# A change to a kernel

A Trainium2 kernel in raw Bass. Each change is traced through the code before it is run; then its result is given, and at the end why.

## The inputs

The reference program's inputs, by name, type and shape:

~~~text
x: float32 [1, 512, 512]
ctx_1024: float32 [1, 8192, 512]
itok_BxS_0_4095: int32 [1, 512]
itok_BxS2_1_4095: int32 [1, 8192]
L0_xattn_W_q: float32 [512, 512]
L0_xattn_b_q: float32 [512]
L0_xattn_W_kv: float32 [512, 1024]
L0_xattn_b_kv: float32 [1024]
L0_xattn_W_o: float32 [512, 512]
L0_xattn_b_o: float32 [512]
L0_attn_w_qkv: float32 [512, 1536]
L0_attn_w_o: float32 [512, 512]
L0_attn_log_scale: float32 [16]
L0_ffn_router_w: float32 [32, 512]
L0_ffn_router_bias: float32 [32]
L0_ffn_gate_w: float32 [32, 128, 512]
L0_ffn_up_w: float32 [32, 128, 512]
L0_ffn_down_w: float32 [32, 512, 128]
L0_ffn_sgate_w: float32 [512, 512]
L0_ffn_sup_w: float32 [512, 512]
L0_ffn_sdown_w: float32 [512, 512]
~~~

## The kernel

This version passes the check below. Parts that the changes do not touch are left out, as marked.

~~~python
import math
from contextlib import ExitStack
import concourse.bass as bass
from concourse import mybir
F32 = mybir.dt.float32
F32R = mybir.dt.float32r
BF16 = mybir.dt.bfloat16
I32 = mybir.dt.int32
ALU = mybir.AluOpType
ACT = mybir.ActivationFunctionType
AX = mybir.AxisListType.X
T = 512
D = 512
NCH = 16
NE = 36
SCALE = 1.0 / math.sqrt(32.0)
EPS = 1e-5
MAGIC = 12582912.0
INV2PI = 0.15915494309189535
P2A = 6.28125
P2B = 0.0019353071795864769
PI_LOW = 3.1415925
HALF_PI = 1.5707963267948966
NEG = -1.0e30
HALVES = [(i + 16) % 32 for i in range(32)]
UNITS = [(c, u) for c in range(NCH - 2) for u in range(8)]
UNITS += [(NCH - 2 + v % 2, 4 * h + u) for h in range(2) for v in range(2) for u in range(4)]
UNIT = {cu: n for n, cu in enumerate(UNITS)}
SINES, COSINES, LAYER_NORM = 12, 24, 36
QUERY_LOW = 12 * 14
ROPE = {12 * 7 + 1: (0, 0), 12 * 7 + 2: (0, 1), 12 * 9: (0, 2), 12 * 10: (0, 3)}
ROTATE_Q = {12 * 8 + 1: 0, 12 * 8 + 2: 1, 12 * 9 + 1: 2, 12 * 10 + 1: 3}
KEY_HIGH = {12 * 8 + 4: (0, 0), 12 * 9 + 6: (0, 1), 12 * 11 + 4: (0, 2), 12 * 12 + 8: (0, 3)}
QUERY_HIGH = {12 * 8 + 7: 0, 12 * 9 + 9: 1, 12 * 11 + 7: 2, 12 * 12 + 11: 3}
Y_HIGH, Y_LOW, KEY_LOW, SCORES, MAXIMA = {}, {}, {}, {}, {}
def first_key(c):
    return 8 * c - (4 if c == NCH - 1 else 0)
# ... lines 38 to 48 left out
HALF_STEPS = 16 * NCH
def step_of(k):
    return k // 16, k % 16 // 4, k % 4 // 2, k % 2
KEYS_READY = {(c_, g_): slot_ + 6 for slot_, (c_, g_) in KEY_HIGH.items()}
slot_ = 12 * 15 - 5
for k_ in range(-1, HALF_STEPS):
# ... lines 55 to 57 left out
    if k_ == 16 * (NCH - 1) - 1:
        FIRST_KEYS = slot_ + 6
    if k_ >= 16 * (NCH - 1) and k_ % 4 == 3:
        MAXIMA[slot_ + 2] = k_ % 16 // 4
SECOND_KEYS = 12 * 8 * NCH + 2
UNIT_SLOTS = 12 * len(UNITS)
SLOTS = max(*SCORES, *MAXIMA, SECOND_KEYS) + 1
LAST_VALUES = min(s_ for s_ in SCORES if s_ >= UNIT_SLOTS)
EXP_TABLE, FIRST_STACK, ROWS_AT = 12 * 13 + 9, 12 * 24 + 7, 12 * 126 + 5
STEPS = 2 * 4 * 4 * NCH
VALUES, queue_, due_ = {}, [], 0
def on_pe(kt):
    return kt % 8 == 7
def pieces_of(z):
    kt = z % 64
    pieces = [(z, q, True) for q in ((None,) if kt in (0, 63) else range(2))]
    if on_pe(kt):
        pieces += [(z, q, False) for q in ((None,) if kt == 7 else range(2))]
    return pieces
def last_piece(piece):
    return piece == pieces_of(piece[0])[-1]
def value_tiles(pieces):
    return [z for z, q, own in pieces if own and q != 0]
for p_ in range(STEPS):
    VALUES[p_] = []
    if p_ % 2:
        queue_ += pieces_of(p_ // 2)
    if p_ % 3 == 2:
        due_ = min(due_ + 27, 34)
        while due_ >= 8 and len(queue_) > 3 + p_ % 2 and 2 * queue_[0][0] + 4 <= p_:
            VALUES[p_].append(queue_.pop(0))
            due_ -= 8 * (2 if VALUES[p_][-1][1] is None else 1)
VALUES_END = queue_
def sums_done(z):
    g, kt = z // 64, z % 64
    return 56 * g + kt - kt // 8 + (not on_pe(kt))
SLOTS_1 = 2048
PAIRS = 32
NXS = 4
NO = 4
BUFFERS = 13
SLOT = [n % BUFFERS for n in range(34)]
def transfers(n):
    return len(halves(n - 1)) if 16 < n < 33 else 2 if SLOT[n] == BUFFERS - 1 else 1
def landed(n):
    return sum(16 * transfers(k) for k in range(n + 1) if SLOT[k] == SLOT[n])
def experts(n):
    return 32 if n == 0 else 34 if n == 33 else 2 * (n - 1)
def halves(i):
    return range(2 if i < PAIRS - 1 else 1)
def build(nc, A, out):
    with ExitStack() as top:
        program(nc, A, out, top)
def program(nc, A, out, top):
    def sem(name):
        return top.enter_context(nc.semaphore(name))
    def stack():
        st = ExitStack()
        def sb(name, shape, dt=F32):
            return st.enter_context(nc.sbuf_tensor(name, shape, dt))
        return st, sb
    def load(queue, to, of):
        to, of = (a.bitcast(F32) if a.dtype == F32R else a for a in (to, of))
        return queue.dma_start(to, of)
    pe, act, dve, pool, sp = nc.tensor, nc.scalar, nc.vector, nc.gpsimd, nc.sync
    kscr = nc.dram_tensor("kscr", (4, NCH, 2, 128, 512), F32, kind="Internal").ap()
    vscr = nc.dram_tensor("vscr", (4, NCH, 128, 512), F32, kind="Internal").ap()
    cscr = nc.dram_tensor("cscr", (8, 2, 2, 16, 2, 512), F32, kind="Internal").ap()
    qscr = nc.dram_tensor("qscr", (4, 128, 4, 512), F32, kind="Internal").ap()
    xscr = nc.dram_tensor("xscr", (512, 512), F32, kind="Internal").ap()
    oscr = nc.dram_tensor("oscr", (2048, 512), F32, kind="Internal").ap()
    tscr = nc.dram_tensor("tscr", (2 * SLOTS_1, 1), I32, kind="Internal").ap()
    PS = top.enter_context(nc.psum_tensor("PS", [128, 8, 512], F32))
# ... lines 131 to 134 left out
    X = sbp("X", [128, 4, 512])
# ... lines 136 to 145 left out
    R = [sbr(f"R{i}", [128, 4, 512], F32R) for i in range(4)]
# ... lines 147 to 150 left out
    wide_2 = sbc("wide_2", [128, 5120])
# ... lines 152 to 162 left out
    first, sb1 = stack()
# ... lines 164 to 182 left out
    NB = 4 * NCH
# ... lines 184 to 204 left out
    def turned(c, g, step):
        return 4 * (4 * (c - 1) + g) + step
    def scored(k):
        return k + 2
    def last_b(c, g):
        return 16 * c + 4 * g + 3
    def free_keys(c):
        return UNIT[c, 7] + 1
    def values_of(c):
        return y if c == NCH - 2 else vo
    def unit_bank(n):
        return (6, 7, 4, 5)[n % 4] if n < 8 else 6 + n % 2
    def y_low_ready(engine, c):
        if c < 2:
            engine.wait_ge(yl_dve, c + 1)
        else:
            engine.wait_ge(yl_pool, c - 1)
    def split_product(o, lh, ll, rh, rl):
        for k in range(4):
            pe.matmul(o, lh(k), rh(k), start=k == 0, stop=False)
            pe.matmul(o, lh(k), rl(k), start=False, stop=False)
            last = pe.matmul(o, ll(k), rh(k), start=False, stop=k == 3)
        return last
# ... lines 228 to 241 left out
    def first_pe():
# ... lines 243 to 245 left out
        for i in range(3):
            pe.matmul(PS[:, i, :], cosv[0:9, 128 * (i // 2):128 * (i // 2) + 128],
                      posf[:, (i % 2) * 512:(i % 2) * 512 + 512], start=True, stop=True).then_inc(pos_spread, 1)
        for i in range(6):
            pe.matmul(PS[:, 7, 0:128], ident[:, :], ident[:, :], start=True, stop=True)
        for n, (c, u) in enumerate(UNITS):
# ... lines 252 to 276 left out
            for m in range(12):
# ... lines 278 to 289 left out
                if 12 * n + m == ROWS_AT:
                    pe.wait_ge(kv_taken, n)
                    maxima_rows(0)
        pe.wait_ge(kv_taken, len(UNITS) - 1)
        for slot in range(UNIT_SLOTS, SLOTS):
            first_scores(slot)
# ... lines 296 to 318 left out
    def maxima_rows(g):
        pe.wait_ge(nm_done, g + 1)
        if g:
            pe.wait_ge(row_done, g)
        for qt in range(4):
            last = pe.transpose(PS[0:4, 7, qt * 128:(qt + 1) * 128], nm[:, g:16:4, qt], ident[:, :])
        last.then_inc(rows_made, 1)
# ... lines 326 to 373 left out
    def take_values(n):
        c, u = UNITS[n]
        act.copy(values_of(c)[:, :, (u - 4) * 128:(u - 3) * 128],
                 PS[:, unit_bank(n), :].rearrange("p (g n) -> p g n", g=4)).then_inc(kv_taken, 1)
# ... lines 378 to 426 left out
    def act_rows(g):
        act.wait_ge(rows_made, g + 1)
        act.copy(nmT[32 * g:32 * g + 4, :], PS[0:4, 7, :]).then_inc(row_done, 1)
    def first_dve():
# ... lines 431 to 437 left out
        for g in range(4):
            cols = slice(g * 128, (g + 1) * 128)
            dve.wait_ge(w_high, g + 1)
            dve.tensor_tensor(Wl[:, :, cols], wk[:, :, cols], Wh[:, :, cols].bitcast(F32), ALU.subtract).then_inc(w_low, 1)
        dve.wait_ge(const_in, 32)
        for i in range(3):
            dve.wait_ge(pos_spread, i + 1)
            dve.tensor_scalar(ang[:, i * 512:(i + 1) * 512], PS[:, i, :], cst[:, 0:1], None, ALU.mult).then_inc(angles, 1)
        dve.wait_ge(angles, 3)
        dve.tensor_scalar(nn[:, :], ang[:, :], INV2PI, MAGIC, ALU.mult, ALU.add).then_inc(angles, 1)
        dve.wait_ge(angles, 4)
        dve.tensor_scalar(nn[:, :], nn[:, :], MAGIC, None, ALU.subtract).then_inc(angles, 1)
        dve.wait_ge(angles, 5)
        dve.scalar_tensor_tensor(ang[:, :], nn[:, :], -P2A, ang[:, :], ALU.mult, ALU.add).then_inc(angles, 1)
# ... lines 452 to 463 left out
        for n in range(len(UNITS)):
            if n == 7:
                for t in range(4):
                    cols = slice(t * 128, (t + 1) * 128)
                    dve.wait_ge(xT_high, t + 1)
                    dve.tensor_tensor(xl[:, :, cols], PS[:, t, :].rearrange("p (c n) -> p c n", c=4),
                                      xh[:, :, cols].bitcast(F32), ALU.subtract).then_inc(xT_low, 1)
            for m in range(12):
                first_dve_side(12 * n + m)
        for slot in range(UNIT_SLOTS, SLOTS):
            first_dve_side(slot)
    def first_dve_side(slot):
# ... lines 476 to 529 left out
        if slot in MAXIMA:
            g = MAXIMA[slot]
            dve.wait_ge(max_taken, last_b(NCH - 1, g) + 1)
            dve.tensor_reduce(nm[:, g:16:4, :], mpart[:, g:16:4, :, :], AX, ALU.max, negate=True).then_inc(nm_done, 1)
    def larger(k):
        c, g, qp, which = step_of(k)
        for j in range(2):
            for t in range(2):
                last = dve.tensor_tensor_reduce(
                    out=rel[k % 2][:, j, t, :], in0=PS[:, 2 * (k % 2) + j, 256 * t:256 * t + 256], in1=rel[k % 2][:, j, t, :],
                    scale=1.0, scalar=NEG, op0=ALU.add, op1=ALU.max,
                    accum_out=mpart[:, 4 * (2 * which + j) + g, 2 * qp + t, c:c + 1])
        return last
# ... lines 543 to 588 left out
    def load_y(c):
        load(sp, y[:, :, :], A["y"][c].rearrange("p (k n) -> p k n", k=4)).then_inc(y_in, 16)
    def load_cs(c):
        for r in range(0, 128, 32):
            load(sp, cs[c % 2][r:r + 32, :, :],
                 cscr[c // 2, c % 2].rearrange("s f t n -> (s f) t n")).then_inc(cs_in[c % 2], 16)
    def load_queries(g):
        for i, part in enumerate((0, 1, 0)):
            for j, to in enumerate((Wh, Wl)):
                load(sp, to[32 * i:32 * i + 32, :, :].rearrange("p a b -> p (a b)")
                     .rearrange("p (h g n) -> p h g n", h=2, g=4)[:, :, g, :],
                     qscr[part].rearrange("(j h p) g n -> p j h g n", j=2, h=2)[:, j, :, g, :]).then_inc(stack_in[g], 16)
    def load_rows(g):
        sp.wait_ge(row_done, g + 1)
        for j, to in enumerate((Wh, Wl)):
            load(sp, to[96:97, :, :].rearrange("p a b -> p (a b)")
                 .rearrange("p (h g n) -> p h g n", h=2, g=4)[:, :, g, :],
                 nmT[32 * g + 2 * j:32 * g + 2 * j + 2, :]).then_inc(stack_in[g], 16)
    def load_k(n):
        g, c, i = n // NCH, n % NCH, n % 3
        for row, part in ((0, 0), (32, 0), (64, 1)):
            load(sp, kp[i][row:row + 32, :, :],
                 kscr[g, c, part].rearrange("(h p) n -> p h n", h=4)).then_inc(k_in[i], 16)
    def load_v(n):
        load(sp, vt[n % 3], vscr[n // NCH, n % NCH].rearrange("p (j n) -> p j n", j=4)).then_inc(v_in[n % 3], 16)
# ... lines 614 to 692 left out
    P = [sb2(f"P{i}", [128, 4, 512]) for i in range(4)]
# ... lines 694 to 698 left out
    on = [sb2("on0", [128, 512]), o3]
    bo = sb2("bo", [128, 512])
    O, DEN = PS[:, 6, :], PS[:, 7, :]
# ... lines 702 to 708 left out
    def Qs(ix):
        if ix % 4 == 0:
            return first_stack[0:97, ix // 4, :]
        x_, o_ = (Wh, Wl)[ix // 8], ix % 8 * 512
        return x_[0:97, o_ // 1024, o_ % 1024:o_ % 1024 + 512]
    def scores_done(s):
        return 2 * s + 2
    def second_pe():
        pe.wait_ge(relued, HALF_STEPS)
        pe.wait_ge(consts, 1)
        for p in range(STEPS):
# ... lines 720 to 736 left out
            if p == 5:
                pe.wait_ge(kv_taken, len(UNITS))
            if p in (5, 7, 9):
                maxima_rows(p // 2 - 1)
# ... lines 741 to 750 left out
        cols = slice(0, 512) if q is None else slice(256 * q, 256 * q + 256)
# ... lines 752 to 770 left out
    def denominators(g):
        pe.wait_ge(summed, 56 * (g + 1))
        for i in range(2):
            for hd in range(4):
                ins = pe.matmul(PS[32 * hd:32 * hd + 32, 7, :], ones[:, :], acc[g % 2][i][:, hd, :],
                                start=False, stop=i == 1)
        ins.then_inc(den_made, 1)
# ... lines 778 to 806 left out
    def take_output(g):
        act.wait_ge(o_made, g + 1)
        if g > 1:
            act.wait_ge(oT_low, g - 1)
        act.copy(on[g % 2][:, :], O).then_inc(o_taken, 1)
    def split_output(g):
        act.wait_ge(o_scaled, 2 * g + 2)
        act.activation(R[0][:, g, :], on[g % 2][:, :], ACT.Identity, bias=cst[:, 16 + g:17 + g]).then_inc(oT_high, 1)
    def second_dve():
        dve.wait_ge(k_turned, turned(NCH - 1, 3, 4))
        for p in range(STEPS):
            if p % 2:
                add_up(p // 2)
            for z in value_tiles(VALUES[p]):
                if z >= 64 and z % 64 == 2:
                    scale_output(z // 64 - 1)
                if z >= 64 and z % 64 == 6:
                    low_output(z // 64 - 1)
# ... lines 825 to 842 left out
    def scale_output(g):
        o = on[g % 2]
        dve.wait_ge(den_made, g + 1)
        dve.reciprocal(rec[:, :], DEN).then_inc(o_scaled, 1)
        dve.wait_ge(o_scaled, 2 * g + 1)
        dve.wait_ge(o_taken, g + 1)
        dve.tensor_tensor(o[:, :], o[:, :], rec[:, :], ALU.mult).then_inc(o_scaled, 1)
    def low_output(g):
        dve.wait_ge(oT_high, g + 1)
        dve.scalar_tensor_tensor(R[1][:, g, :], on[g % 2][:, :], cst[:, 16 + g:17 + g], R[0][:, g, :].bitcast(F32),
                                 ALU.add, ALU.subtract).then_inc(oT_low, 1)
# ... lines 854 to 937 left out
    V2 = sbe("V2", [128, 4, 512])
# ... lines 939 to 954 left out
    PT = [sbq(f"PT{j}", [128, 4, 512 - 128 * j]) for j in range(4)]
# ... lines 956 to 970 left out
    w_lows, split3 = sem("w_lows"), sem("split3")
    pair_in = [sem(f"pair_in{i}") for i in range(BUFFERS)]
    slot_of = [first_pair[:, :], Wp[:, 0, :], Wp[:, 1, :], Wp[:, 2, :], wide[:, 9216:12288]]
    def load_pair(n):
        e = experts(n)
        load(sp, slot_of[SLOT[n]].rearrange("p (e n) -> p e n", e=2),
             A["w_e"][e:e + 2].rearrange("e p n -> p e n")).then_inc(pair_in[SLOT[n]], 16)
    ROWS = [slice(32 * hd, 32 * hd + 32) for hd in range(4)]
    TILES = (((3, 0),), ((2, 0),), ((1, 0), (0, 256)))
    def blocks(u, half):
        return [(qt, off, j) for qt, off in TILES[u % 3] for j in range(qt + 1)][2 * half:2 * half + 2]
    def turn_on_act(half, n):
        return half == 0 and n == 1
    SIDE, BY_ACT, BY_DVE, ON_ACT = {}, [], [], []
    def side_use(key, on_act):
        SIDE[key] = len(ON_ACT)
        ON_ACT.append(on_act)
        BY_ACT.append(sum(ON_ACT))
        BY_DVE.append(len(ON_ACT) - sum(ON_ACT))
    def side_turn(u, half):
        for n in range(len(blocks(u, half))):
            side_use(("turn", u, half, n), turn_on_act(half, n))
# ... lines 993 to 1010 left out
    def side_bank(k):
        return (1, 6, 0)[k % 3]
    def side_emptied(engine, k):
        if ON_ACT[k]:
            engine.wait_ge(side_act, BY_ACT[k])
        else:
            engine.wait_ge(side_dve, BY_DVE[k])
    def last_turn(u):
        return SIDE["turn", u, 1, len(blocks(u, 1)) - 1]
    def out_products(qt, o, parts, first, last):
        for k in parts:
            for i, (a_, b_) in enumerate(((0, 2), (0, 3), (1, 2))):
                ins = pe.matmul(o, R[a_][:, k, qt * 128:(qt + 1) * 128], R[b_][:, k, :],
                                start=first and k == parts[0] and i == 0, stop=last and k == parts[-1] and i == 2)
        return ins
    def keep_busy(n, x, spare):
        for _ in range(n):
            pe.matmul(PS[:, spare, :], x[:, 0, 0:128], x[:, 0, :], start=True, stop=True)
    def turn_input(nth, made):
        for t in range(4):
            pe.wait_ge(norms, 17 * nth + 14 + t)
            for c in range(4):
                ins = pe.transpose(PS[:, 4 + t, c * 128:(c + 1) * 128], xn2[:, t, c * 128:(c + 1) * 128], ident[:, :])
            ins.then_inc(made, 1)
    def third_pe():
# ... lines 1036 to 1040 left out
        for qt in range(3):
            out_products(qt, PS[:, qt, :], (3,), False, True).then_inc(outs, 1)
        out_products(3, PS[:, 3, :], (0, 1, 2, 3), True, True).then_inc(outs, 1)
        pe.wait_ge(early_high, 1)
        keep_busy(13, wh[0], 4)
# ... lines 1046 to 1070 left out
        pe.wait_ge(split3, 6)
        pe.wait_ge(w_lows, 16)
        pe.wait_ge(raised, 23)
        out_products(0, PS[:, 2, :], (0, 1, 2), True, False)
# ... lines 1075 to 1081 left out
        for qt in range(3):
            out_products(qt, PS[:, 2 + qt, :], (3,), False, True).then_inc(outs, 1)
        out_products(3, PS[:, 5, :], (0, 1, 2, 3), True, True).then_inc(outs, 1)
        keep_busy(13, R[3], 0)
        turn_input(1, xT2_made)
    def project(part, u):
        k_ = SIDE["project", part, u]
        if u == 0:
            pe.wait_ge(w_lows, 4 * part + 4)
        if k_ > 2:
            side_emptied(pe, k_ - 3)
        cols = slice(u * 128, (u + 1) * 128)
# ... lines 1094 to 1127 left out
    def turn_over(u, half):
        if half == 0:
            pe.wait_ge(raised, 2 * u + 2)
        for n, (qt, off, j) in enumerate(blocks(u, half)):
            k = SIDE["turn", u, half, n]
            side_emptied(pe, k - 3)
            for hd in range(4):
                ins = pe.transpose(PS[:, side_bank(k), 128 * hd:128 * hd + 128],
                                   P2[u % 3][:, hd, off + 128 * j:off + 128 * j + 128], ident[:, :])
            ins.then_inc(side_made, 1)
# ... lines 1138 to 1155 left out
    def split_high(made, high):
        for t in range(4):
            act.wait_ge(made, t + 1)
            act.copy(R[0][:, :, t * 128:(t + 1) * 128],
                     PS[:, 4 + t, :].rearrange("p (c n) -> p c n", c=4)).then_inc(high, 1)
# ... lines 1161 to 1210 left out
    def take_projection(part, u):
        k = SIDE["project", part, u]
        act.wait_ge(side_made, k + 1)
        if part == 0:
            act.mul(qk[0][:, u, :], PS[:, side_bank(k), :], SCALE).then_inc(side_act, 1)
        else:
            act.copy((qk[1] if part == 1 else V2)[:, u, :], PS[:, side_bank(k), :]).then_inc(side_act, 1)
    def raise_scores(u, hp):
        act.wait_ge(shifts, 2 * u + hp + 1)
        if u > 2 and hp == 0:
            act.wait_ge(side_made, last_turn(u - 3) + 1)
        for hd in (2 * hp, 2 * hp + 1):
            for qt, off in TILES[u % 3]:
                w = 128 * (qt + 1)
                c = 16 * (u // 3) + 4 * qt + hd
                ins = act.activation(P2[u % 3][:, hd, off:off + w], PS[:, 2 + hd, off:off + w], ACT.Exp,
                                     bias=nmx[:, c:c + 1], accum_out=den[:, c:c + 1])
        ins.then_inc(raised, 1)
    def turned_to(qt, j):
        return PT[j][:, :, 128 * (qt - j):128 * (qt - j) + 128]
    def take_turned(u):
        qt, off, j = blocks(u, 0)[1]
        k = SIDE["turn", u, 0, 1]
        act.wait_ge(side_made, k + 1)
        if u > 2:
            act.wait_ge(pv2_made, u // 3)
        act.copy(turned_to(qt, j), PS[:, side_bank(k), :].rearrange("p (h n) -> p h n", h=4)).then_inc(side_act, 1)
    def take_shares(g):
        k = SIDE["share", g]
        act.wait_ge(side_made, k + 1)
        if g > 1:
            act.wait_ge(at_done, g - 1)
        act.copy(rt[g % 2][:, :], PS[:, side_bank(k), :]).then_inc(side_act, 1)
# ... lines 1244 to 1257 left out
    def split_low(high, low):
        for t in range(4):
            cols = slice(t * 128, (t + 1) * 128)
            dve.wait_ge(high, t + 1)
            dve.tensor_tensor(R[1][:, :, cols], PS[:, 4 + t, :].rearrange("p (c n) -> p c n", c=4),
                              R[0][:, :, cols].bitcast(F32), ALU.subtract).then_inc(low, 1)
    def third_dve():
        dve.wait_ge(den_made, 4)
# ... lines 1266 to 1317 left out
    def shift(u, hp):
        dve.wait_ge(scored, 2 * u + hp + 1)
        for qt, off in TILES[u % 3]:
            w = 128 * (qt + 1)
            c = 16 * (u // 3) + 4 * qt + 2 * hp
            ins = dve.tensor_reduce(nmx[:, c:c + 2], PS[:, 2 + 2 * hp:4 + 2 * hp, off:off + w], AX, ALU.max, negate=True)
        ins.then_inc(shifts, 1)
    def empty_turned(u, half):
        for n, (qt, off, j) in enumerate(blocks(u, half)):
            if turn_on_act(half, n):
                continue
            k = SIDE["turn", u, half, n]
            dve.wait_ge(side_made, k + 1)
            if u > 2 and u % 3 == 0 and half == 0:
                dve.wait_ge(pv2_made, u // 3)
            dve.tensor_copy(turned_to(qt, j), PS[:, side_bank(k), :].rearrange("p (h n) -> p h n", h=4)).then_inc(side_dve, 1)
    def weighted(g):
# ... lines 1335 to 1344 left out
        if g == 0:
            dve.wait_ge(w_lows, 12)
        dve.tensor_tensor(at_[:, g, :], PS[:, 7, :], rt[g % 2][:, :], ALU.mult).then_inc(at_done, 1)
    def third_pool():
        pool.wait_ge(den_made, 4)
        pool.memset(ones_b[:, :], 1.0).then_inc(blank, 1)
        for i in range(2):
            pool.wait_ge(early_high, i + 1)
            for k in range(4):
                pool.tensor_tensor(wl[i][:, k, :], W0[i][:, k, :], wh[i][:, k, :].bitcast(F32), ALU.subtract).then_inc(w_lows, 1)
        pool.wait_ge(router_in, 80)
        pool.tensor_copy(tri_b[:, :], tri[:, :]).then_inc(blank, 1)
        pool.wait_ge(vw_high, 1)
        for k in range(4):
            pool.tensor_tensor(wl[2][:, k, :], at_[:, k, :], wh[2][:, k, :].bitcast(F32), ALU.subtract).then_inc(w_lows, 1)
        pool.wait_ge(side_made, SIDE["project", 2, 3] + 1)
        pool.wait_ge(qw_in, 48)
        for k in range(4):
            pool.tensor_copy(R[2][:, k, :], W0[0][:, k, :]).then_inc(wo2_high, 1)
            pool.wait_ge(wo2_high, k + 1)
            pool.tensor_tensor(R[3][:, k, :], W0[0][:, k, :], R[2][:, k, :].bitcast(F32), ALU.subtract).then_inc(w_lows, 1)
        for g in range(3):
            pool.wait_ge(at_done, g + 1)
# ... lines 1368 to 1370 left out
    def third_sp():
# ... lines 1372 to 1375 left out
        load(sp, rb[:, :], A["router_b"].to_broadcast([128, 32])).then_inc(router_in, 16)
        sp.wait_ge(w_lows, 4)
        load(sp, W0[0][:, :, :], A["w_o"].rearrange("(k p) n -> p k n", p=128)).then_inc(qw_in, 16)
        load(sp, rows[:, :], A["c_rows"].to_broadcast([128, 230])).then_inc(router_in, 16)
# ... lines 1380 to 1397 left out
    M = sbm("M", [128, 4, 32])
# ... lines 1399 to 1415 left out
    cmp_ = sbm("cmp", [128, 1024])
    steps = cmp_[:, 0:224].rearrange("p (e s) -> p e s", e=32)
    diag = cmp_[:, 0:256].rearrange("p (j m) -> p j m", j=2)
    wj = sbm("wj", [128, 4, 4])
    wsum = sbm("wsum", [128, 4])
    hs = [sbm(f"hs{i}", [128, 512]) for i in range(2)]
    in_pair = hs[1][:, :].rearrange("p (c n) -> p c n", c=16)
    sgs = sbm("sgs", [128, 512])
    xs = [sbm(f"xs{i}", [128, 512]) for i in range(NXS)]
    xsT = [sbm(f"xsT{i}", [128, 4, 128]) for i in range(4)]
    sg = [sbm(f"sg{i}", [128, 128]) for i in range(2)]
    h = [sbm(f"h{i}", [128, 128]) for i in range(3)]
    hT = [sbm(f"hT{i}", [128, 128]) for i in range(2)]
    O_ = sbm("O_", [128, NO, 512])
    O = [O_[:, i, :] for i in range(NO)]
    in_row = O_[:, :, :].rearrange("p i n -> p (i n)").rearrange("p (c n) -> p c n", c=16)
    Wq = sbm("Wq", [128, 3, 3072])
    slot_of += [wide[:, 3072 * i:3072 * (i + 1)] for i in range(2)]
    slot_of += [wide_2[:, 0:3072]]
    slot_of += [Wq[:, i, :] for i in range(3)]
    slot_of += [wide[:, 6144:9216]]
    last_buffer = [wide_2[:, 3072:4608], V2[:, :, :].rearrange("p t d -> p (t d)")[:, 0:1536]]
    G = plain.rearrange("p (t j d) -> p t j d", t=4, j=4)
    first_rows, gap_rows, tile_rows, step_rows = rows[:, 0:32], rows[:, 32:64], rows[:, 64:95], rows[:, 95:102]
    numbers = rows[:, 102:230]
    table = PS[:, 7, 256:256 + PAIRS]
    def weights(n, b):
        if SLOT[n] == BUFFERS - 1:
            return last_buffer[b]
        return slot_of[SLOT[n]][:, 1536 * b:1536 * (b + 1)]
    def gate_up(n, b, k):
        return weights(n, b)[:, 0:1024].rearrange("p (u k n) -> p u k n", u=2, k=4)[:, :, k, :]
    def load_of(i):
        return 1 + i
    def hidden_made(i):
        return 2 + i + 1
    def products_made(i):
        return 4 + i + 1
    SHARED_HIDDEN = (1, 2, 2 + PAIRS + 1, 2 + PAIRS + 2)
    SHARED_MADE = (2, 4, 4 + PAIRS + 2, 4 + PAIRS + 4)
    x_kept, x_out = sem("x_kept"), sem("x_out")
    xs_in = [sem(f"xs_in{i}") for i in range(NXS)]
    o_out = [sem(f"o_out{i}") for i in range(NO)]
    g_in = [sem(f"g_in{t}") for t in range(4)]
    g_half = sem("g_half")
    routed, ranks, shared_out = sem("routed"), sem("ranks"), sem("shared_out")
    table_made = sem("table_made")
    xs_turned, gu_made, h_turned, out_made = sem("xs_turned"), sem("gu_made"), sem("h_turned"), sem("out_made")
    exps_done, silu_done, o_done, diag_done = sem("exps_done"), sem("silu_done"), sem("o_done"), sem("diag_done")
    choice, shares4, listed = sem("choice"), sem("shares4"), sem("listed")
    xsT_done, h_made, hT_done, x_done = sem("xsT_done"), sem("h_made"), sem("hT_done"), sem("x_done")
    SHARED = ((4, 5), (2, 3), (6, 7), (4, 5))
    SHARED_IN = ((0, 0), (0, 1), (33, 0), (33, 1))
    def shared_products(e):
        pe.wait_ge(pair_in[SLOT[SHARED_IN[e][0]]], landed(SHARED_IN[e][0]))
        for i in range(2):
            for k in range(4):
                if e == 0 and i == 0 and k == 2:
                    rank_choices()
                if e == 1 and i == 1 and k == 1:
                    fill_table()
                ins = pe.matmul(PS[:, SHARED[e][i], :], weights(*SHARED_IN[e])[:, i * 512 + k * 128:i * 512 + (k + 1) * 128],
                                xT[:, k, :], start=k == 0, stop=k == 3)
            ins.then_inc(gu_made, 1)
    def shared_down(e):
        pe.wait_ge(h_made, e + 1)
        for t in range(4):
            if e == 0 and t == 2:
                pe.wait_ge(h_made, 2)
            ins = pe.matmul(PS[:, t, :], hs[e % 2][:, t * 128:(t + 1) * 128], weights(*SHARED_IN[e])[:, 1024:1536],
                            start=e == 0, stop=e == 1)
        ins.then_inc(shared_out, 1)
    def fill_table():
        pe.wait_ge(listed, 9)
        for n in range(16):
            ins = pe.matmul(table, in_row[:, n, :], in_pair[:, n, :], start=n == 0, stop=n == 15)
        ins.then_inc(table_made, 1)
    def last_parts():
        pe.wait_ge(xsT_done, PAIRS)
        shared_products(2)
        pe.wait_ge(h_made, hidden_made(PAIRS - 1))
        shared_products(3)
        pe.wait_ge(hT_done, PAIRS)
        pe.wait_ge(o_done, PAIRS)
        for e in (2, 3):
            pe.wait_ge(h_made, SHARED_HIDDEN[e])
            for t in range(4):
                ins = pe.matmul(PS[:, t, :], hs[e % 2][:, t * 128:(t + 1) * 128], weights(33, e - 2)[:, 1024:1536],
                                start=e == 2, stop=e == 3 and t < 3)
                if e == 3 and t < 3:
                    ins.then_inc(shared_out, 1)
        pe.wait_ge(diag_done, 2)
        pe.wait_ge(g_in[3], 16)
        for j in (2, 3):
            ins = pe.matmul(PS[:, 3, :], diag[:, j - 2, :], G[:, 3, j, :], start=False, stop=j == 3)
        ins.then_inc(shared_out, 1)
    def rank_choices():
        pe.wait_ge(choice, 14)
        pe.wait_ge(blank, 2)
        for to in range(4):
            for t in range(to + 1):
                pe.matmul(PS[:, 6, 32 * to:32 * to + 32], (tri_b if t == to else ones_b)[:, :], Mb[:, t, :],
                          start=t == 0, stop=t == to)
        for t in range(4):
            ins = pe.matmul(PS[:, 7, 128:160], ones_b[:, :], Mb[:, t, :], start=t == 0, stop=t == 3)
        ins.then_inc(ranks, 1)
    def turn_tokens(i):
        pe.wait_ge(xs_in[i % NXS], 16 * (i // NXS + 1))
        if i > 1:
            pe.wait_ge(xsT_done, i - 1)
        for k in range(4):
            ins = pe.transpose(PS[:, 6 + i % 2, k * 128:(k + 1) * 128], xs[i % NXS][:, k * 128:(k + 1) * 128], ident[:, :])
        ins.then_inc(xs_turned, 1)
    def pair_products(i):
        n = load_of(i)
        pe.wait_ge(xsT_done, i + 1)
        pe.wait_ge(pair_in[SLOT[n]], landed(n))
        if i > 1:
            pe.wait_ge(h_made, hidden_made(i - 2))
        for k in range(4):
            for b in halves(i):
                ins = pe.matmul(PS[64 * b:64 * b + 64, 4 + i % 2, 0:256], xsT[i % 4][:, k, 64 * b:64 * b + 64],
                                gate_up(n, b, k), start=k == 0, stop=k == 3)
        ins.then_inc(gu_made, 1)
    def turn_hidden(i):
        r = 64 * len(halves(i))
        pe.wait_ge(h_made, hidden_made(i))
        if i > 1:
            pe.wait_ge(hT_done, i - 1)
        else:
            pe.wait_ge(x_done, i + 1)
        pe.transpose(PS[:, i % 2, 0:r], h[i % 3][0:r, :], ident[0:r, 0:r]).then_inc(h_turned, 1)
    def pair_down(i):
        n = load_of(i)
        pe.wait_ge(hT_done, i + 1)
        if i > 1:
            pe.wait_ge(o_done, i - 1)
        else:
            pe.wait_ge(x_done, i + 3)
        for b in halves(i):
            ins = pe.matmul(PS[64 * b:64 * b + 64, 2 + i % 2, :], hT[i % 2][:, 64 * b:64 * b + 64],
                            weights(n, b)[:, 1024:1536], start=True, stop=True)
        ins.then_inc(out_made, 1)
    def fourth_pe():
        pe.wait_ge(router_in, 80)
        for t in range(4):
            pe.wait_ge((xT2_act, xT2_dve)[t % 2], t // 2 + 1)
            for k in range(4):
                ins = pe.matmul(PS[:, 1, 32 * t:32 * t + 32], xT[:, k, t * 128:(t + 1) * 128], rw[:, k, :],
                                start=k == 0, stop=k == 3)
        ins.then_inc(routed, 1)
        shared_products(0)
        shared_products(1)
        shared_down(0)
        turn_tokens(0)
        shared_down(1)
        turn_tokens(1)
        for i in range(0, PAIRS + 2, 2):
            older = [z for z in (i - 3, i - 2) if z >= 0]
            for z in older:
                turn_hidden(z)
            for z in (i + 2, i + 3):
                if z < PAIRS:
                    turn_tokens(z)
            for z in older:
                pair_down(z)
            for z in (i, i + 1):
                if z < PAIRS:
                    pair_products(z)
        turn_hidden(PAIRS - 1)
        pair_down(PAIRS - 1)
        last_parts()
    def fourth_act():
        act.wait_ge(norms, 34)
        load(act, xscr.rearrange("(t p) d -> p t d", p=128), xn2[:, :, :]).then_inc(x_kept, 16)
        act.wait_ge(choice, 15)
        for t in range(4):
            act.activation(exps[:, t, :], lg[:, t, :], ACT.Exp, bias=shift4[:, t:t + 1],
                           accum_out=total[:, t:t + 1]).then_inc(exps_done, 1)
        shared_silu(0)
        shared_silu(1)
        for i in range(0, PAIRS + 2, 2):
            for z in (i - 3, i - 2):
                if z >= 0:
                    keep_output(z)
            for z in (i, i + 1):
                if z < PAIRS:
                    silu(z)
        keep_output(PAIRS - 1)
        act.wait_ge(shares4, 12)
        for j in (2, 3):
            act.mul(diag[:, j - 2, :], ident[:, :], wj[:, 3, j:j + 1]).then_inc(diag_done, 1)
        shared_silu(2)
        shared_silu(3)
    def shared_silu(e):
        act.wait_ge(gu_made, SHARED_MADE[e] - 1)
        if e:
            act.wait_ge(h_made, SHARED_HIDDEN[e - 1])
        act.activation(sgs[:, :], PS[:, SHARED[e][0], :], ACT.Silu).then_inc(silu_done, 1)
    def silu(i):
        r = 64 * len(halves(i))
        act.wait_ge(gu_made, products_made(i))
        if i > 1:
            act.wait_ge(h_made, hidden_made(i - 2))
        act.activation(sg[i % 2][0:r, :], PS[0:r, 4 + i % 2, 0:128], ACT.Silu).then_inc(silu_done, 1)
    def keep_output(z):
        r = 64 * len(halves(z))
        act.wait_ge(out_made, z + 1)
        if z >= NO:
            act.wait_ge(o_out[z % NO], 16 * (z // NO))
        act.copy(O[z % NO][0:r, :], PS[0:r, 2 + z % 2, :]).then_inc(o_done, 1)
    def of_tokens(a):
        return a.rearrange("p (o e) -> p o e", o=1).to_broadcast([128, 4, 32])
    def choose():
# ... lines 1630 to 1644 left out
        dve.wait_ge(choice, 12)
        dve.tensor_scalar(Mb[:, :, :], M[:, :, :], -3.0e38, None, ALU.is_equal).then_inc(choice, 2)
        dve.tensor_scalar(shift4[:, :], m8[:, :, 0], -1.0, None, ALU.mult).then_inc(choice, 1)
    def give_slots():
        rank, count = PS[:, 6, 0:128].rearrange("p (t e) -> p t e", t=4), PS[:, 7, 128:160]
# ... lines 1650 to 1675 left out
    def list_slots():
        def spread(a, n):
            return a.rearrange("p (c o) -> p c o", o=1).to_broadcast([128, 16, n])
        def of_choices(a, n):
            return a.rearrange("p (o n) -> p o n", o=1).to_broadcast([128, 16, n])
        dve.wait_ge(choice, 33)
        dve.tensor_scalar(low[:, :, :], at_slot[:, :, :], 127, None, ALU.bitwise_and).then_inc(listed, 1)
        dve.tensor_scalar(at_slot[:, :, :], at_slot[:, :, :], 7, None, ALU.logical_shift_right).then_inc(listed, 1)
        dve.wait_ge(listed, 1)
        dve.tensor_copy(lowf[:, :], low[:, :, :].rearrange("p t j -> p (t j)")).then_inc(listed, 1)
# ... lines 1686 to 1694 left out
    def list_choices():
        dve.wait_ge(table_made, 1)
        dve.tensor_scalar(nobody[:, :], table, 0.0, float(1 << 20), ALU.is_equal, ALU.mult).then_inc(listed, 1)
        dve.wait_ge(listed, 10)
        dve.scalar_tensor_tensor(whose[:, :], table, -1.0, nobody[:, :], ALU.add, ALU.add).then_inc(listed, 1)
        dve.wait_ge(listed, 11)
        dve.tensor_scalar(whose_x[:, :], whose[:, :], 2, None, ALU.logical_shift_right).then_inc(listed, 1)
    def find_owners():
        c3 = cmp_[:, 0:992].rearrange("p (k e) -> p k e", e=32)
        dve.tensor_tensor(c3, tiles[1][:, 32:64].rearrange("p (o e) -> p o e", o=1).to_broadcast([128, 31, 32]),
                          tile_rows.rearrange("p (k o) -> p k o", o=1).to_broadcast([128, 31, 32]), ALU.is_le).then_inc(shares4, 1)
        dve.wait_ge(shares4, 1)
        dve.tensor_reduce(owner[:, :], c3, AX, ALU.add).then_inc(shares4, 1)
        dve.wait_ge(shares4, 2)
        dve.tensor_scalar(w_expert[:, :], owner[:, :], 31.0, None, ALU.min).then_inc(shares4, 1)
    def weigh_choices():
        c4 = cmp_[:, 0:512].rearrange("p (t j e) -> p t j e", t=4, j=4)
# ... lines 1712 to 1727 left out
        dve.wait_ge(shares4, 9)
        dve.tensor_scalar(wsum[:, :], wsum[:, :], 1e-12, None, ALU.max).then_inc(shares4, 1)
        dve.wait_ge(shares4, 10)
        dve.reciprocal(wsum[:, :], wsum[:, :]).then_inc(shares4, 1)
# ... lines 1732 to 1734 left out
    def shared_hidden(e):
        dve.wait_ge(silu_done, SHARED_HIDDEN[e])
        dve.wait_ge(gu_made, SHARED_MADE[e])
        if e > 1:
            dve.wait_ge(shared_out, e - 1)
        dve.tensor_tensor(hs[e % 2][:, :], sgs[:, :], PS[:, SHARED[e][1], :], ALU.mult).then_inc(h_made, 1)
    def empty_tokens(i):
        dve.wait_ge(xs_turned, i + 1)
        if i > 3:
            dve.wait_ge(gu_made, products_made(i - 4))
        dve.tensor_copy(xsT[i % 4][:, :, :], PS[:, 6 + i % 2, :].rearrange("p (k n) -> p k n", k=4)).then_inc(xsT_done, 1)
    def gate_hidden(i):
        r = 64 * len(halves(i))
        dve.wait_ge(silu_done, hidden_made(i))
        if i > 2:
            dve.wait_ge(h_turned, i - 2)
        dve.tensor_tensor(h[i % 3][0:r, :], sg[i % 2][0:r, :], PS[0:r, 4 + i % 2, 128:256],
                          ALU.mult).then_inc(h_made, 1)
    def keep_turned(z):
        r = 64 * len(halves(z))
        dve.wait_ge(h_turned, z + 1)
        if z > 1:
            dve.wait_ge(out_made, z - 1)
        dve.tensor_copy(hT[z % 2][:, 0:r], PS[:, z % 2, 0:r]).then_inc(hT_done, 1)
    def fourth_dve():
# ... lines 1760 to 1768 left out
        empty_tokens(1)
        dve.wait_ge(shared_out, 2)
        for t in range(4):
            dve.tensor_tensor(X[:, t, :], X[:, t, :], PS[:, t, :], ALU.add).then_inc(x_done, 1)
# ... lines 1773 to 1797 left out
        for t in range(4):
            dve.wait_ge(shared_out, 2 + t + 1)
            dve.wait_ge(x_done, 4 * t + 8 if t < 3 else 18)
            dve.tensor_tensor(X[:, t, :], X[:, t, :], PS[:, t, :], ALU.add).then_inc(x_done, 1)
    def fetch_tokens(i):
        if i >= NXS:
            pool.wait_ge(xs_turned, i - NXS + 1)
        pool.indirect_dma_start(xs[i % NXS][:, :], None, xscr, bass.IndirectOffsetOnAxis(ap=whose_x[:, i:i + 1], axis=0),
                                bounds_check=511, oob_is_err=False).then_inc(xs_in[i % NXS], 16)
    def store_outputs(i):
        r = 64 * len(halves(i))
        pool.wait_ge(o_done, i + 1)
        pool.indirect_dma_start(oscr, bass.IndirectOffsetOnAxis(ap=whose[0:r, i:i + 1], axis=0), O[i % NO][0:r, :], None,
                                bounds_check=2047, oob_is_err=False).then_inc(o_out[i % NO], 16)
    def fourth_pool():
        pool.wait_ge(xT2_act, 2)
        pool.wait_ge(xT2_dve, 2)
        for i in range(NXS):
            ins = pool.memset(xs[i][:, :], 0.0)
        ins.then_inc(blank, 1)
        pool.wait_ge(listed, 12)
        pool.wait_ge(x_kept, 16)
        pool.wait_ge(blank, 3)
        for i in range(NXS):
            fetch_tokens(i)
        for i in range(-2, PAIRS + 2, 2):
            for z in (i + 2 + NXS, i + 3 + NXS):
                if z < PAIRS:
                    fetch_tokens(z)
            for z in (i - 3, i - 2):
                if z >= 0:
                    store_outputs(z)
        store_outputs(PAIRS - 1)
    def load_further(n, b):
        k = 2 * (n - 17) + b
        e = sp.value_load(w_expert[0:1, k:k + 1], min_val=0, max_val=31)
        load(sp, weights(n, b), A["w_e"][bass.ds(e, 1)].rearrange("e p n -> (e p) n")).then_inc(pair_in[SLOT[n]], 16)
    def load_half(n, b):
        load(sp, weights(n, b), A["w_e"][experts(n) + b]).then_inc(pair_in[SLOT[n]], 16)
    def fourth_sp():
        sp.wait_ge(outs, 8)
        sp.wait_ge(at_low, 1)
        sp.wait_ge(w_lows, 16)
        for n in range(5, 11):
            load_pair(n)
        load_half(12, 0)
        sp.wait_ge(xT2_act, 2)
        sp.wait_ge(xT2_dve, 2)
        load_pair(11)
        sp.wait_ge(xs_in[0], 16)
        sp.wait_ge(x_kept, 16)
        load_half(12, 1)
        sp.wait_ge(shares4, 3)
        for n in range(13, 34):
            if n == 13:
                sp.wait_ge(shared_out, 2)
            else:
                sp.wait_ge(out_made, n - 13)
            if n < 17 or n == 33:
                load_pair(n)
            else:
                for b in halves(n - 1):
                    load_further(n, b)
        for i in range(NO):
            sp.wait_ge(o_out[i], 16 * len(range(i, PAIRS, NO)))
        sp.wait_ge(out_made, PAIRS)
        chosen = oscr.rearrange("(t p j) d -> t p j d", p=128, j=4)
        load(sp, G[:, 0, 0:2, :], chosen[0, :, 0:2, :]).then_inc(g_half, 16)
        load(sp, G[:, 0, 2:4, :], chosen[0, :, 2:4, :]).then_inc(g_in[0], 16)
        for t in range(1, 4):
            load(sp, G[:, t, :, :], chosen[t]).then_inc(g_in[t], 16)
        for t in range(4):
            sp.wait_ge(x_done, 18 + t + 1)
            load(sp, out[0, t * 128:(t + 1) * 128, :], X[:, t, :]).then_inc(x_out, 16)
        sp.wait_ge(x_out, 64)
    fourth_pe()
    fourth_act()
    fourth_dve()
    fourth_pool()
    fourth_sp()
    fourth.close()
    last_.close()
    cross.close()
    base.close()
def kernel(**inputs):
    import numpy as np
    import concourse.bacc as _bacc
    from concourse import mybir as _mybir
    from concourse.bass_utils import run_bass_kernel_spmd as _run
    I = {k: np.asarray(v) for k, v in inputs.items()}
# ... lines 1888 to 1900 left out
    cols = np.concatenate([perm, 512 + perm, 1024 + np.arange(512)])
# ... lines 1902 to 1938 left out
    down = np.concatenate([I["L0_ffn_down_w"].transpose(0, 2, 1),
                           I["L0_ffn_sdown_w"].reshape(512, 4, 128).transpose(1, 2, 0)])
    w_e = np.empty((NE, 128, 1536), f)
# ... lines 1942 to 1946 left out
    feed, A = {}, {}
    for name, a in ar.items():
        a = np.ascontiguousarray(a)
        feed["in_" + name] = a
        A[name] = nc.dram_tensor("in_" + name, a.shape, _mybir.dt.from_np(a.dtype), kind="ExternalInput").ap()
    out = nc.dram_tensor("out_0", (1, 512, 512), _mybir.dt.float32, kind="ExternalOutput").ap()
# ... lines 1953 to 1956 left out
~~~

## The check

Each version is built for the chip and then run in the instruction-level simulator with its race detector on. The run must end, and the outputs must be finite and agree with the reference within bounds. A version can fail by a data race, a semaphore race, a deadlock, NaN or inf, wrong values, a read of memory that it has not written, or a refusal by the build. The simulator fills memory that was never written with NaN and refuses most reads of bytes that still belong to an earlier tile. The race detector takes semaphore waits and drains, with what follows from them, as order. Queue order serves between TensorE's matmuls and transposes, except in the row-tile case below; on another engine it does not order a compute instruction's write after an earlier compute instruction's read, whatever the distance. It also counts as data races, when nothing orders them, two engines on one PSUM bank and 32-partition quadrant, reads included; two matmuls from different row tiles of one tiling mode into one bank and quadrant; and two Pool instructions in which different Q7 cores both read or both write the same 16 partitions, the cores being counted from each operand's start partition. A wait on an engine's compute instruction covers its earlier compute instructions. Most reads of SBUF or PSUM bytes last written under another tensor's name are refused, padding included.

## Change 1, to the kernel above

~~~diff
--- before.py
+++ after.py
@@ -97,8 +97,15 @@
 NO = 4
 BUFFERS = 13
 SLOT = [n % BUFFERS for n in range(34)]
+EXTRA = 13
+APART = ((13, 1), (14, 0), (14, 1), (15, 0), (15, 1), (16, 0), (16, 1))
 def transfers(n):
-    return len(halves(n - 1)) if 16 < n < 33 else 2 if SLOT[n] == BUFFERS - 1 else 1
+    if n < BUFFERS:
+        return 2 if n == BUFFERS - 1 else 1
+    return sum(2 if (n, b) in APART else 3 if (b, place_of(n, b)) == (0, EXTRA) else 1
+               for b in (range(2) if n == 33 else halves(n - 1)))
+def place_of(n, b):
+    return n % BUFFERS if b else n % (BUFFERS + 1)
 def landed(n):
     return sum(16 * transfers(k) for k in range(n + 1) if SLOT[k] == SLOT[n])
 def experts(n):
@@ -1439,12 +1446,19 @@
     first_rows, gap_rows, tile_rows, step_rows = rows[:, 0:32], rows[:, 32:64], rows[:, 64:95], rows[:, 95:102]
     numbers = rows[:, 102:230]
     table = PS[:, 7, 256:256 + PAIRS]
+    extra = [wide_2[:, 4608:5120], V2[:, :, :].rearrange("p t d -> p (t d)")[:, 1536:2048], cmp_[:, 512:1024]]
     def weights(n, b):
-        if SLOT[n] == BUFFERS - 1:
+        if place_of(n, b) == BUFFERS - 1:
             return last_buffer[b]
-        return slot_of[SLOT[n]][:, 1536 * b:1536 * (b + 1)]
+        return slot_of[place_of(n, b)][:, 1536 * b:1536 * (b + 1)]
+    def in_extra(n, b):
+        return b == 0 and place_of(n, b) == EXTRA
     def gate_up(n, b, k):
-        return weights(n, b)[:, 0:1024].rearrange("p (u k n) -> p u k n", u=2, k=4)[:, :, k, :]
+        if in_extra(n, b):
+            return [(u, extra[u].rearrange("p (k n) -> p k n", k=4)[:, k, :]) for u in range(2)]
+        return [(None, weights(n, b)[:, 0:1024].rearrange("p (u k n) -> p u k n", u=2, k=4)[:, :, k, :])]
+    def down(n, b):
+        return extra[2] if in_extra(n, b) else weights(n, b)[:, 1024:1536]
     def load_of(i):
         return 1 + i
     def hidden_made(i):
@@ -1534,8 +1548,10 @@
             pe.wait_ge(h_made, hidden_made(i - 2))
         for k in range(4):
             for b in halves(i):
-                ins = pe.matmul(PS[64 * b:64 * b + 64, 4 + i % 2, 0:256], xsT[i % 4][:, k, 64 * b:64 * b + 64],
-                                gate_up(n, b, k), start=k == 0, stop=k == 3)
+                for u, w in gate_up(n, b, k):
+                    cols = slice(0, 256) if u is None else slice(128 * u, 128 * u + 128)
+                    ins = pe.matmul(PS[64 * b:64 * b + 64, 4 + i % 2, cols], xsT[i % 4][:, k, 64 * b:64 * b + 64],
+                                    w, start=k == 0, stop=k == 3)
         ins.then_inc(gu_made, 1)
     def turn_hidden(i):
         r = 64 * len(halves(i))
@@ -1554,7 +1570,7 @@
             pe.wait_ge(x_done, i + 3)
         for b in halves(i):
             ins = pe.matmul(PS[64 * b:64 * b + 64, 2 + i % 2, :], hT[i % 2][:, 64 * b:64 * b + 64],
-                            weights(n, b)[:, 1024:1536], start=True, stop=True)
+                            down(n, b), start=True, stop=True)
         ins.then_inc(out_made, 1)
     def fourth_pe():
         pe.wait_ge(router_in, 80)
@@ -1577,12 +1593,15 @@
             for z in (i + 2, i + 3):
                 if z < PAIRS:
                     turn_tokens(z)
+            if i == PAIRS - 2:
+                pair_products(i)
             for z in older:
+                if z == PAIRS - 2:
+                    turn_hidden(PAIRS - 1)
                 pair_down(z)
             for z in (i, i + 1):
-                if z < PAIRS:
+                if z < PAIRS and (z != i or i != PAIRS - 2):
                     pair_products(z)
-        turn_hidden(PAIRS - 1)
         pair_down(PAIRS - 1)
         last_parts()
     def fourth_act():
@@ -1831,33 +1850,70 @@
     def load_further(n, b):
         k = 2 * (n - 17) + b
         e = sp.value_load(w_expert[0:1, k:k + 1], min_val=0, max_val=31)
-        load(sp, weights(n, b), A["w_e"][bass.ds(e, 1)].rearrange("e p n -> (e p) n")).then_inc(pair_in[SLOT[n]], 16)
+        w_e = A["w_e"][bass.ds(e, 1)].rearrange("e p n -> (e p) n")
+        if in_extra(n, b):
+            load_extra(w_e, n, range(3))
+        else:
+            load(sp, weights(n, b), w_e).then_inc(pair_in[SLOT[n]], 16)
+    def load_extra(w_e, n, parts):
+        for x in parts:
+            load(sp, extra[x], w_e[:, 512 * x:512 * x + 512]).then_inc(pair_in[SLOT[n]], 16)
     def load_half(n, b):
         load(sp, weights(n, b), A["w_e"][experts(n) + b]).then_inc(pair_in[SLOT[n]], 16)
+    def load_gate_up(n, b):
+        load(sp, weights(n, b)[:, 0:1024], A["w_e"][experts(n) + b][:, 0:1024]).then_inc(pair_in[SLOT[n]], 16)
+    def load_down(n, b):
+        load(sp, weights(n, b)[:, 1024:1536], A["w_e"][experts(n) + b][:, 1024:1536]).then_inc(pair_in[SLOT[n]], 16)
     def fourth_sp():
+        sp.wait_ge(w_lows, 16)
+        load_pair(7)
+        load_half(12, 0)
         sp.wait_ge(outs, 8)
         sp.wait_ge(at_low, 1)
-        sp.wait_ge(w_lows, 16)
-        for n in range(5, 11):
+        for n in (5, 6, 8, 9, 10):
             load_pair(n)
-        load_half(12, 0)
         sp.wait_ge(xT2_act, 2)
         sp.wait_ge(xT2_dve, 2)
         load_pair(11)
-        sp.wait_ge(xs_in[0], 16)
         sp.wait_ge(x_kept, 16)
         load_half(12, 1)
+        load_extra(A["w_e"][experts(13)], 13, (0, 1))
+        sp.wait_ge(gu_made, SHARED_MADE[0])
+        load_gate_up(14, 0)
         sp.wait_ge(shares4, 3)
-        for n in range(13, 34):
-            if n == 13:
-                sp.wait_ge(shared_out, 2)
+        load_extra(A["w_e"][experts(13)], 13, (2,))
+        sp.wait_ge(gu_made, SHARED_MADE[1])
+        load_gate_up(13, 1)
+        sp.wait_ge(shared_out, 1)
+        load_down(14, 0)
+        sp.wait_ge(shared_out, 2)
+        load_down(13, 1)
+        for i in range(2):
+            sp.wait_ge(gu_made, products_made(i))
+            load_gate_up(14 + i, 1)
+            load_gate_up(15 + i, 0)
+        sp.wait_ge(out_made, 1)
+        load_down(14, 1)
+        load_down(15, 0)
+        sp.wait_ge(gu_made, products_made(2))
+        load_gate_up(16, 1)
+        sp.wait_ge(out_made, 2)
+        load_down(15, 1)
+        load_down(16, 0)
+        sp.wait_ge(out_made, 3)
+        load_down(16, 1)
+        for n in range(17, 34):
+            sp.wait_ge(out_made, n - 14)
+            if n == 33:
+                load_half(n, 0)
             else:
+                load_further(n, 0)
+            if n == 33 or len(halves(n - 1)) > 1:
                 sp.wait_ge(out_made, n - 13)
-            if n < 17 or n == 33:
-                load_pair(n)
-            else:
-                for b in halves(n - 1):
-                    load_further(n, b)
+                if n == 33:
+                    load_half(n, 1)
+                else:
+                    load_further(n, 1)
         for i in range(NO):
             sp.wait_ge(o_out[i], 16 * len(range(i, PAIRS, NO)))
         sp.wait_ge(out_made, PAIRS)
~~~

### Trace

1. The diff, hunk by hunk.
- Constants: adds `EXTRA`, `APART` and `place_of` (half 0 goes to place n % 14, half 1 to n % 13). `transfers` is recounted, while `SLOT` stays n % 13 and still names the semaphore.
- Operands: adds three 512-column pieces, `extra`, in `wide_2`, `V2` and `cmp_`. `weights`, `gate_up` and `down` choose by place.
- `pair_products`: the extra place issues two 128-column matmuls per k instead of one of 256, in bank 4 + i % 2.
- `pair_down`: the operand becomes `down(n, b)`.
- `fourth_pe`: near the end `pair_products(30)` and `turn_hidden(31)` move earlier.
- `fourth_sp`: loads are split and moved; the wait on `xs_in[0]` goes; waits on `gu_made` and `shared_out` come in.

2. Do the counts agree? n=13 gives 3 + 2 transfers, matching pieces (0, 1), piece 2, and the two parts of (13, 1). n=14, 15 and 16 give 2 + 2, matching gate-up and down for each half. n=27 gives 3 + 1, from `load_extra(w_e, n, range(3))` and one half. n=32 gives 1 and n=33 gives 2. `landed(13)` = 16 + 80 = 96, `landed(14)` = 16 + 64 = 80, and `landed(33)` = 16 + 32 + 32 = 80. The totals agree, so no wait asks for more than arrives.

3. Are places free when reloaded in the steady part? For n=17, half 0 goes to place 3, last used by (3, 0) in pair 2, and `out_made >= 3` covers `pair_down(2)`. Half 1 goes to place 4, used by pair 3, and `out_made >= 4` covers it. For n=27, half 0 goes to the extra place, used by pair 12, and `out_made >= 13` covers it. For n=33, half 0 takes place 5 (n=19, pair 18) after 19, and half 1 takes place 7 (n=20, pair 19) after 20. The bytes are ordered.

4. Are the semaphores ordered in the steady part, since the semaphore's previous generation is n-13 while half 0 waits only for `out_made >= n - 14`? For n=17, `pair_in[4]` was last awaited by `pair_products(3)`. PE issues `pair_products(2)` and `pair_products(3)` in trip i=2, and `pair_down(2)` in trip i=4. So `out_made >= 3` implies that the wait for n=4 has passed. For n=20 the wait is in `pair_products(6)`, trip 6, before `pair_down(5)` in trip 8. This closes for both parities.

5. Is the same true in the prologue? `load_extra(A["w_e"][experts(13)], 13, (0, 1))` increments `pair_in[SLOT[13]]`, which is `pair_in[0]`. PE awaits that semaphore in `shared_products(0)` and `shared_products(1)` with `pe.wait_ge(pair_in[SLOT[SHARED_IN[e][0]]], landed(SHARED_IN[e][0]))`, at value 16, for load 0. Before issuing the extra pieces SP has waited on `w_lows`, `outs`, `at_low`, `xT2_act`, `xT2_dve` and `x_kept`. None of these printed waits is on `pair_in[0]`, and none follows `shared_products(0)`. The old code loaded n=13 only after `shared_out >= 2`, behind both waits. Now value 16 can be reached by increments from load 0, by those of an extra piece, or by a mixture.

6. Does the issuing queue close that? The Trainium skill's DMA page says completion is not FIFO per issuing engine, and that two DMAs in flight on one semaphore can let a wait pass early. Load 0 is issued in lines left out; the printed lines contain no wait by SP for its landing. The suspicion stands.

7. The next loads. `sp.wait_ge(gu_made, SHARED_MADE[0])` waits for 2, then `load_gate_up(14, 0)` increments `pair_in[1]`. The PE wait for load 1, `landed(1)` = 16, is in `pair_products(0)`, after both shared products and both shared downs. A `gu_made` of 2 does not imply it. Likewise `load_gate_up(15, 0)` follows `gu_made >= 5`, end of `pair_products(0)`, and increments `pair_in[2]`, awaited at 16 only in `pair_products(1)`. `load_gate_up(16, 0)` follows 6 and increments `pair_in[3]`, awaited in `pair_products(2)`. The memory waits were derived from places mod 14, while the semaphores repeat mod 13. In the prologue nothing printed bridges the one-generation gap.

8. Bytes of the split prologue loads: (14, 0) gate-up overwrites `first_pair` columns 0:1024 after `shared_products(0)`, and its down part waits for `shared_out >= 1`. (13, 1) waits for `gu_made >= 4`, then `shared_out >= 2`. (14, 1) and (15, 0) gate-up lie in place 1, read by pair 0, and wait for 5; their down parts wait for `out_made` 1. These are ordered.

9. The `cmp_` piece, columns 512:1024: `c3` covers 0:992, and its reduce increments `shares4` to 2 before the third increment. SP waits for 3 before writing. `c4`, `steps` and `diag` end at column 512. Prior users of `wide_2[:, 4608:5120]` and `V2` columns 1536:2048, and of `wide_2` before `outs` reaches 8, are partly left out, so nothing is concluded there.

10. The two matmuls per k in one bank: for pair 12, bank 4, partitions 0:64, k=0 issues columns 0:128 with `start=True`, then columns 128:256 with `start=True`. The skill's PSUM page states that `first_mm` clears the written bits of the whole 2 KiB bank in the quadrants written. The second start therefore clears the bits of columns 0:128. At k=1 the first group, with `start=False`, finds clear bits and overwrites, so the k=0 quarter of the gate product is lost. Half b=1 lies in other quadrants and does not matter. Pair 26 (n=27) repeats this in bank 4. On a chip the gate of expert 24's half would be finite and wrong on every schedule.

11. PE tail: trip 30 runs `turn_hidden(27)`, `turn_hidden(28)`, `pair_products(30)`, downs 27 and 28, then `pair_products(31)`. Trip 32 runs `turn_hidden(29)`, `turn_hidden(30)`, `pair_down(29)`, `turn_hidden(31)`, `pair_down(30)`, and then `pair_down(31)` follows. `pair_products(30)` needs `h_made >= 31`, already awaited by `turn_hidden(28)`. `turn_hidden(31)` needs `hT_done >= 30`, which releases bank 1. The DVE order is left out; no cycle appears in the printed waits.

12. Weighing: two faults stand. The fault of step 10 is certain. The unordered increments on `pair_in[0]` to `pair_in[3]` come earlier in the run, and the race detector judges them from order rather than from actual timing. The remaining doubt is whether an unseen line already orders loads 0 to 3. The forecast is a semaphore race first, with the fault of step 10 behind it.

Verdict before the run: it fails with a semaphore race (chance of passing: 4 in 100).

### Result

The version failed with a semaphore race.

~~~text
SemaphoreRace: SP (I-19104) increments semaphore 207:pair_in0 from 16 to 32 and is not ordered after PE (I-17311)'s wait for it >= 16, which can be met by SP (I-17282) (incremented it to 16) and also by this update: on hardware the wait may pass after either.
~~~

## Trying a fix

Step 5 found this: `I-19104` fits the early extra piece taking `pair_in0` from 16 to 32, `I-17282` load 0, `I-17311` PE's wait for 16. Step 7 gives `pair_in[1]` to `pair_in[3]`. SP must first see loads 0 to 3 landed. Step 10's second start is mended too.

~~~diff
--- before.py
+++ after.py
@@ -1547,10 +1547,11 @@
         if i > 1:
             pe.wait_ge(h_made, hidden_made(i - 2))
-        for k in range(4):
-            for b in halves(i):
-                for u, w in gate_up(n, b, k):
-                    cols = slice(0, 256) if u is None else slice(128 * u, 128 * u + 128)
-                    ins = pe.matmul(PS[64 * b:64 * b + 64, 4 + i % 2, cols], xsT[i % 4][:, k, 64 * b:64 * b + 64],
-                                    w, start=k == 0, stop=k == 3)
+        for part in range(2 if in_extra(n, 0) else 1):
+            for k in range(4):
+                for b in halves(i):
+                    for u, w in gate_up(n, b, k)[part:part + 1]:
+                        cols = slice(0, 256) if u is None else slice(128 * u, 128 * u + 128)
+                        ins = pe.matmul(PS[64 * b:64 * b + 64, 4 + i % 2, cols], xsT[i % 4][:, k, 64 * b:64 * b + 64],
+                                        w, start=k == 0, stop=k == 3)
         ins.then_inc(gu_made, 1)
     def turn_hidden(i):
@@ -1878,4 +1879,6 @@
         sp.wait_ge(x_kept, 16)
         load_half(12, 1)
+        for n in range(4):
+            sp.wait_ge(pair_in[SLOT[n]], landed(n))
         load_extra(A["w_e"][experts(13)], 13, (0, 1))
         sp.wait_ge(gu_made, SHARED_MADE[0])
~~~

Increments for loads 13 to 16 now follow those of loads 0 to 3, which the PE waits counted, so they are safe even before PE waits. No count changes. The gate group ends before the up group starts, so the cleared bits no longer matter. SP's new waits need loads 0 to 3 issued earlier, which is likely. The main risk is a hidden data race: `load_pair(7)` and `load_half(12, 0)` precede `outs`, and earlier users of the extra pieces are partly unseen. Chance of passing: 77 in 100.

The patched version failed with a data race.

~~~text
RaceCondition: Single-core race (core 0)
WRITE(wide) without proper synchronization with prior op READ(wide) which is PE instruction #8199, but this WRITE is only synchronized with PE instructions through #8198. The current op is SDMA packets on HWDGE queue of SP (qSPDynamicHW) engines 0,1,2,3,4,5,6,7,8,9,10,11,12,13,14,15 (#507 on engine 0).
Prior Instruction I-18141 :  PE Matmult wait:S[pair_in7]>=80 out=[dt.float32@PS_set+3072:[[4096, 128], [1, 512]]] in=[dt.float32@xT_set:[[2048, 128], [1, 512]], dt.float32@wide_set:[[12288, 128], [1, 128]]] start_tensor_calc=True stop_tensor_calc=False tile_size=(128, 128) tile_position=(0, 0) 
[cut]
~~~

### A second try, on top of the first

The semaphore race is gone; a data race that it hid shows. `I-18141` waits for `pair_in7` at 80, `landed(33)`, and writes `PS` at 3072, bank 6: it is the first matmul of `shared_products(2)`, reading (33, 0). `place_of` puts that at 33 % 14 = 5, `wide[:, 0:3072]`. SP's write of `wide` is likely a load into `G`, a view of the left-out `plain`: it waits only for `out_made` 32, which ends at `pair_down(31)`, one instruction (#8198) before the read #8199. The message is cut. Formerly load 33 lay in place 7, `wide_2`. It has to lie there again; delaying `G` would also serve, but holds up the tail. Half 0 of place 7 is last read by load 21, pair 20, so its reload needs `out_made` 21.

~~~diff
--- before.py
+++ after.py
@@ -106,5 +106,5 @@
                for b in (range(2) if n == 33 else halves(n - 1)))
 def place_of(n, b):
-    return n % BUFFERS if b else n % (BUFFERS + 1)
+    return n % BUFFERS if b or n == 33 else n % (BUFFERS + 1)
 def landed(n):
     return sum(16 * transfers(k) for k in range(n + 1) if SLOT[k] == SLOT[n])
@@ -1907,5 +1907,5 @@
         load_down(16, 1)
         for n in range(17, 34):
-            sp.wait_ge(out_made, n - 14)
+            sp.wait_ge(out_made, n - 12 if n == 33 else n - 14)
             if n == 33:
                 load_half(n, 0)
~~~

Both halves of load 33 now lie in `wide_2`, as in the passing kernel, clear of `G`. `out_made` 21 follows every read of (21, 0) and comes before load 33 is needed, with loads up to 32 already issued, so no deadlock arises. `transfers(33)` stays 2 and `landed(33)` 80. The run got past the early loads and the extra place, which lowers the remaining risk. Left are later conflicts over `G` or the outputs, and the comparison of values. Chance of passing: 90 in 100.

The patched version passed the check.

The pass confirms the two patches together; the patched version was not run on a chip. They cure the reported races and keep the extra place; no run tested the gate and up regrouping alone. Load 33's half 0 now waits for `out_made` 21 in place of 19, and half 1, which SP issues after it, is held by the same wait instead of by 20. "it waits only for `out_made` 32" is false: `o_out` is awaited too. That `G` lies in `wide` was guessed: the line of `plain` is left out and the message is cut before it names the write's place. The pass after load 33 left `wide` agrees with the guess. "SP must first see" is too strong: waiting behind PE's waits also serves.

## Why change 1 failed

The rule that decides is one of order. An increment that a wait did not count is safe when it is ordered after that wait, or after the increments that the wait counted; here it had neither. `SLOT` still repeats every 13, while half 0's memory repeats every 14. The original kernel loaded n=13 only after `sp.wait_ge(shared_out, 2)`, behind both shared products.

The second fault has a rule of its own: a buffer given to a late load must not be written again until its last reader is done, so later writers count as well as earlier users. Load 33 is read in `last_parts`, after the count that SP awaits for the `G` loads. Before the change its place was `wide_2`, which protected it.

A chip could be harmed: the Trainium skill's page on DMA says two transfers in flight on one semaphore can let a wait pass before the first has landed. No chip run shows it here.

The trace in hindsight. The forecast of the first failure was right, but step 12 counts two faults where there were three: it misses the data race on load 33, which the next run reported. Step 5 decided the forecast, naming `pair_in[0]`, the value 16 and the missing wait. Step 6 rested on left-out lines for the issue of load 0; the message settles that SP made that increment (I-17282). Step 3 looked at the earlier users of load 33's places but not at the `G` loads that follow, so its "The bytes are ordered" does not hold for (33, 0). Step 9 has a false line, "`c4`, `steps` and `diag` end at column 512": only `c4` ends there, `steps` ends at 224 and `diag` at 256, so its conclusion holds. Step 7's further pairs, on `pair_in[1]` to `pair_in[3]`, agree with the code, but no run showed them alone. Step 10's loss of the k=0 part of the gate was not shown by a run either; the patched version lacks it, since it ends the gate group before the up group starts.

To carry over. When buffers get a new rotation but keep their old semaphores, check for each early load that its increment is ordered after the previous generation's wait on that semaphore, or after the increments that this wait counted, apart from whether its bytes are free. For the last loads, check also what is written over the new place afterwards.
